# A change to a kernel

A Trainium2 kernel in raw Bass. Each change is traced through the code before it is run; then its result is given, and at the end why.

## The inputs

From the reference program:

~~~python
kernel_name = 'mk_seq_postln_d1_jaxref_r8_83b021'
~~~

The reference program's inputs, by name, type and shape:

~~~text
L0_attn_embeddings: float32 [8, 512, 128]
L0_attn_W_Q: float32 [128, 128]
L0_attn_W_K: float32 [128, 128]
L0_attn_W_V: float32 [128, 128]
L0_ffn_gate_w: float32 [128, 8]
L0_ffn_gate_b: float32 [8]
L0_ffn_w1: float32 [8, 128, 512]
L0_ffn_b1: float32 [8, 512]
L0_ffn_w2: float32 [8, 512, 128]
L0_ffn_b2: float32 [8, 128]
L0_ffn_ln_g: float32 [128]
L0_ffn_ln_b: float32 [128]
~~~

## The kernel

This version passes the check below. Parts that the changes do not touch are left out, as marked.

~~~python
from contextlib import ExitStack
import concourse.bass as bass
from concourse import mybir
F32 = mybir.dt.float32
F16 = mybir.dt.float16
BF16 = mybir.dt.bfloat16
I32 = mybir.dt.int32
U32 = mybir.dt.uint32
U8 = mybir.dt.uint8
ALU = mybir.AluOpType
ACT = mybir.ActivationFunctionType
AX = mybir.AxisListType
P = 128
GROUPS = (5, 3)
UNROLL = 8
LAG = 3
W1_LAG = 3
AHEAD = 2
PAUSE = 200
TEMPERATURE = 0.9
EPS = 1e-5
BSCALE = 64.0
MASKED = -1e30
RSQRT_MAGIC = float(0x5F3759DF)
def moe_block(nc, emb, W_Q, W_K, W_V, gate_w, gate_b, w1, b1, w2, b2, ln_g, ln_b, out):
    B, S, D = emb.shape
    E, _, F = w1.shape
    TB = S // P
    NT = B * TB
    N = NT * P
    FC = F // P
    TOPK = 2
    SCALE = float(D) ** -0.5
    G = len(GROUPS)
# ... lines 35 to 40 left out
    SLOTS = sum(region[g] * E + (E - 1) * P for g in range(G))
    J = sum(group_tiles)
    MOST_TILES = max(group_tiles)
    BODIES = -(-J // UNROLL)
    LAST = J - (BODIES - 1) * UNROLL
    BOUND = group_first[1] // UNROLL
    BLOCKS = 2 * E - 1
    ROW = D + 2
    GATE, BACK = D, D + 1
    slots = nc.dram_tensor("slots", [SLOTS, ROW], F32, kind="Internal").ap()
    returned = nc.dram_tensor("returned", [TOPK * N + G * BLOCKS * P, D], F32, kind="Internal").ap()
    ctx = ExitStack()
    with ctx:
        def sb(name, shape, dt=F32):
            return ctx.enter_context(nc.sbuf_tensor(name, shape, dt))
        def sem(name):
            return ctx.enter_context(nc.semaphore(name))
# ... lines 58 to 60 left out
        before = sb("before", [P, P], F16)
# ... lines 62 to 76 left out
        OFF = [P * i * (i + 1) // 2 for i in range(TB + 1)]
# ... lines 78 to 121 left out
        LO = 32
# ... lines 123 to 127 left out
        RING = 4
# ... lines 129 to 134 left out
        Y_RING = 16
        y = x[:, 0:Y_RING, :]
        SETS = []
# ... lines 138 to 145 left out
        bank = [ctx.enter_context(nc.psum_tensor(f"bank{i}", [P, 512], F32)) for i in range(8)]
# ... lines 147 to 150 left out
        const_ready = sem("const_ready")
# ... lines 152 to 194 left out
        NCONST, FIRST_CONST = 14 + len(SETS), 4
        UNITS = 3
        UNIT = [(0, 1), (2,), (3,)]
        block = ctx.enter_context(nc.Block())
        def xn(t):
            return rows[:, 0, t, 0:D]
        def returns_of(g):
            end = group_first[g] + group_tiles[g]
            return [16 * len(range(s, end, Y_RING)) for s in range(Y_RING)]
        LOAD_AT = group_first[1] + 14
        ADD_AT = group_first[1] + 7
        FINAL_AT = group_first[1] + 8
        UNITS_A_TILE = 2
        EARLY_TILES, LATE_TILES = (SETS[n][1] - SETS[n][0] for n in (0, 2))
        LATE_ACT = LATE_TILES // 4 * 2
        NORM_AT = ((0, 0, FINAL_AT + 7), (1, 0, FINAL_AT + 12), (0, 1, FINAL_AT + 18))
        @block.sync
        def _(sp):
            emb_t = emb.rearrange("b (t p) d -> b p t d", p=P)
            def load_x(b):
                sp.dma_start(x[:, b * TB:(b + 1) * TB, :], emb_t[b]).then_inc(x_loaded[b], 16)
            def copy_rows(b):
                tiles = slice(b * TB, (b + 1) * TB)
                sp.wait_ge(xn_ready, b + 1)
                sp.dma_start(rows[:, 1, tiles, 0:D], rows[:, 0, tiles, 0:D]).then_inc(rows_copied[b], 16)
            def fill_pads(g, e, at):
                sp.dma_start(slots[bass.ds(at, P), :], empty[:, g * BLOCKS + e, :]).then_inc(padded_out[g], 16)
            def pad_rows(g):
                _, at = nc.values_load_multi_w_load_instructions(
                    pad_at[0:1, g, :], engines=[mybir.EngineType.SP], min_val=0, max_val=SLOTS - P,
                    skip_runtime_bounds_check_because="a region has room for a tile behind its last row")
                return at
            def tile_rows(first, n):
                _, at = nc.values_load_multi_w_load_instructions(
                    row_of[0:1, bass.ds(first, n)], engines=[mybir.EngineType.SP], min_val=0, max_val=SLOTS - P,
                    skip_runtime_bounds_check_because="table_link() computes a tile's first row")
                return at
            def tile_experts(first, n):
                _, e = nc.values_load_multi_w_load_instructions(
                    expert_of[0:1, bass.ds(LAG + first, n)], engines=[mybir.EngineType.SP], min_val=0, max_val=E - 1,
                    skip_runtime_bounds_check_because="table_link() computes 0 .. E - 1")
                return e
            def load_w1(j, e):
                sp.wait_ge(h_psum, j - UNROLL + 1)
                sp.dma_start(w1_now[:, j % UNROLL, :], w1[bass.ds(e, 1)].rearrange("a p f -> (a p) f")).then_inc(w1_loaded[j % UNROLL], 16)
            def load_slots(s, at):
                sp.dma_start(slot_x[:, s, :], slots[bass.ds(at, P), :]).then_inc(slot_loaded[s], 16)
            def load_pair(n):
                t0, t1, _ = SETS[n]
                for k in range(TOPK):
                    sp.dma_start(pair[:, k, t0:t1, :],
                                 returned[k * N + t0 * P:k * N + t1 * P, :].rearrange("(p t) d -> p t d", p=P)).then_inc(pair_loaded[n], 16)
# ... lines 247 to 255 left out
            for r in (0, LO):
                sp.dma_start(bias_f[r:r + E, :], b2).then_inc(bias_loaded, 16)
            for b in range(3, B):
                load_x(b)
            for row, src in ((lng, ln_g), (lnb, ln_b)):
                sp.dma_start(row[:], src.rearrange("(a e) -> a e", a=1).broadcast_to([P, D])).then_inc(small_loaded, 16)
            for e in range(E):
                sp.dma_start(w1_all[:, e, :], w1[e]).then_inc(ew_loaded, 16)
                sp.dma_start(w2_all[:, e * FC * D:(e + 1) * FC * D].rearrange("p (c d) -> p c d", c=FC),
                             w2[e].rearrange("(c p) d -> p c d", p=P)).then_inc(ew_loaded, 16)
            sp.wait_ge(const_ready, NCONST)
            for g in range(G):
                first = region_0[g] + region[g] * E
                sp.dma_start(slots[first:first + (E - 1) * P, :].rearrange("(j p) w -> p j w", p=P),
                             empty[:, g * BLOCKS + E:(g + 1) * BLOCKS, :]).then_inc(emptied, 16)
            for b in range(group_b0[1]):
                copy_rows(b)
            copy_rows(group_b0[1])
            sp.wait_ge(numbers_ready, 1)
            for e, at in enumerate(pad_rows(0)):
                fill_pads(0, e, at)
            rest = list(range(group_b0[1] + 1, B))
            for b in rest[:-1]:
                copy_rows(b)
            sp.wait_ge(dispatched[0], 16 * TOPK * GROUPS[0] * TB)
            sp.wait_ge(padded_out[0], 16 * E)
            sp.wait_ge(emptied, 16 * G)
            for s, at in enumerate(tile_rows(0, UNROLL)):
                load_slots(s, at)
            copy_rows(rest[-1])
            def body(i, pads=()):
                tiles = LAST if isinstance(i, int) and i == BODIES - 1 else UNROLL
                at = tile_rows(i * UNROLL, tiles)
                late = isinstance(i, int) and i >= BOUND
                first_w1 = max(i * UNROLL - W1_LAG, BOUND * UNROLL) if late else 0
                experts = tile_experts(first_w1, i * UNROLL + tiles - W1_LAG - first_w1) if late else []
                for s in range(tiles):
                    j = i * UNROLL + s
                    sp.wait_ge(slot_read, j - (UNROLL - 1))
                    sp.sem_inc(wait_held, 1)
                    if isinstance(i, int) and j == group_first[1]:
                        sp.wait_ge(dispatched[1], 16 * TOPK * GROUPS[1] * TB)
                        sp.wait_ge(padded_out[1], 16 * E)
                    load_slots(s, at[s])
                    if late and j - W1_LAG >= BOUND * UNROLL:
                        load_w1(j - W1_LAG, experts[j - W1_LAG - first_w1])
                    if pads:
                        fill_pads(1, s, pads[s])
                    if isinstance(i, int):
                        for n, (t0, t1, g) in enumerate(SETS):
                            if g == 0 and j == LOAD_AT + 2 * n:
                                if n == 0:
                                    for r, done in enumerate(returns_of(0)):
                                        sp.wait_ge(y_returned[r], done)
                                load_pair(n)
# ... lines 311 to 314 left out
            for i in range(BOUND, BODIES):
                body(i)
            for k, e in enumerate(tile_experts(J - W1_LAG, W1_LAG)):
                load_w1(J - W1_LAG + k, e)
            for r, done in enumerate(returns_of(1)):
                sp.wait_ge(y_returned[r], done)
            for n, (t0, t1, g) in enumerate(SETS):
                if g == 1:
                    load_pair(n)
            out_p = out.rearrange("b (t p) d -> p (b t) d", p=P)
            for n, (t0, t1, _) in enumerate(SETS):
                sp.wait_ge(res_ready[n], (t1 - t0) // 2)
                sp.dma_start(out_p[:, t0:t1, :], pair[:, 1, t0:t1, :]).then_inc(stored, 16)
            sp.wait_ge(stored, 16 * len(SETS))
        @block.tensor
        def _(pe):
            def transpose_x(b):
                pe.wait_ge(x_loaded[b], 16)
                if b:
                    pe.wait_ge(v_ready, b)
                for t in range(TB):
                    m = nc.tensor.transpose(A0[:, t * P:(t + 1) * P], x[:, b * TB + t, :], ident[:])
                m.then_inc(xT_psum, 1)
            def project_g(b):
                pe.wait_ge(xT_ready, b + 1)
                nc.tensor.matmul(A0[:], mqk[:], xT[:], start=True, stop=True).then_inc(g_psum, 1)
            def project_v(b):
                pe.wait_ge(g_ready, b + 1)
                for t in range(TB):
                    m = nc.tensor.matmul(A0[:, t * P:(t + 1) * P], xT[:, t * P:(t + 1) * P], wv[:], start=True, stop=True)
                m.then_inc(v_psum, 1)
            def scores(b):
                pe.wait_ge(g_ready, b + 1)
                if b:
                    pe.wait_ge(probs_ready, b * UNITS)
                for u in range(UNITS):
                    for i in UNIT[u]:
                        nc.tensor.matmul(score[i], gT[:, i * P:(i + 1) * P], xT[:, 0:(i + 1) * P], start=True, stop=False)
                        m = nc.tensor.matmul(score[i][:, i * P:(i + 1) * P], ident_b[:], mask[:], start=False, stop=True)
                    m.then_inc(scores_psum, 1)
            def transpose_probs(b, u):
                bk = (T0, T1, T0)[u]
                pe.wait_ge(probs_ready, b * UNITS + (u + 1))
                if u == 2:
                    pe.wait_ge(pT_ready, b * UNITS + 1)
                elif u == 0 and b:
                    pe.wait_ge(pT_ready, b * UNITS)
                o0 = OFF[UNIT[u][0]]
                for i in UNIT[u]:
                    for j in range(i + 1):
                        o = OFF[i] + j * P
                        m = nc.tensor.transpose(bk[:, o - o0:o - o0 + P], probs[:, o:o + P], ident[:])
                m.then_inc(pT_psum, 1)
            def weigh_values(b, u):
                pe.wait_ge(pT_ready, b * UNITS + (u + 1))
                if u == 0:
                    pe.wait_ge(v_ready, b + 1)
                    if b:
                        pe.wait_ge(attn_read, b)
                for i in UNIT[u]:
                    for j in range(i + 1):
                        o = OFF[i] + j * P
                        m = nc.tensor.matmul(O[:, i * P:(i + 1) * P], probsT[:, o:o + P], v[:, j, :],
                                             start=(j == 0), stop=(j == i))
                if u == UNITS - 1:
                    m.then_inc(attn_psum, 1)
            def transpose_xn(b):
                pe.wait_ge(xn_ready, b + 1)
                if b:
                    pe.wait_ge(logits_read, b)
                    pe.wait_ge(route_read, b)
                else:
                    pe.wait_ge(b1_ready, 1)
                for t in range(TB):
                    m = nc.tensor.transpose(A1[:, t * P:(t + 1) * P], xn(b * TB + t), ident[:])
                m.then_inc(xnT_psum, 1)
            def gate(b):
                pe.wait_ge(xnT_ready, b + 1)
                if b == 0:
                    pe.wait_ge(gate_loaded, 32)
                for t in range(TB):
                    m = nc.tensor.matmul(A1[:, t * E:(t + 1) * E], xnT[:, t * P:(t + 1) * P], gw[:], start=True, stop=True)
                m.then_inc(logits_psum, 1)
            def prefix_sums(b):
                pe.wait_ge(both_ready, b + 1)
                where = prefix_psum
                nc.tensor.matmul(where, before[:], both[:, b % 2, :, :].rearrange("p t e -> p (t e)"), start=True, stop=False)
                for t in range(TB):
                    m = nc.tensor.matmul(where[:, (t + 1) * E:].rearrange("p (t e) -> p t e", e=E), ones_h[:],
                                         both[:, b % 2, t:t + 1, :].broadcast_to([P, TB - t, E]),
                                         start=False, stop=(t == TB - 1))
                m.then_inc(route_psum, 1)
            def step(b):
                if b < B - 1:
                    transpose_x(b + 1)
                transpose_probs(b, 0)
                transpose_probs(b, 1)
                if b < B - 1:
                    project_g(b + 1)
                if b > 1:
                    prefix_sums(b - 2)
                weigh_values(b, 0)
                transpose_probs(b, 2)
                weigh_values(b, 1)
                weigh_values(b, 2)
                if b < B - 1:
                    project_v(b + 1)
                if b:
                    transpose_xn(b - 1)
                if b < B - 1:
                    scores(b + 1)
                if b:
                    gate(b - 1)
            pe.wait_ge(const_ready, FIRST_CONST)
            pe.wait_ge(w_loaded, 48)
            nc.tensor.transpose(A1[:, 0:P], wq[:], ident[:])
            nc.tensor.transpose(A1[:, P:2 * P], wk[:], ident[:]).then_inc(wT_psum, 1)
            transpose_x(0)
            pe.wait_ge(wT_ready, 1)
            nc.tensor.matmul(A1[:, 2 * P:3 * P], wqkT[:, 0:P], wqkT[:, P:2 * P], start=True, stop=True).then_inc(m_psum, 1)
            pe.wait_ge(m_ready, 1)
            project_g(0)
            project_v(0)
            scores(0)
            pe.wait_ge(b1_loaded, 16)
            nc.tensor.transpose(A1[:, 0:E * FC], b1_rows[:], ident[0:E * FC, 0:E * FC]).then_inc(b1_psum, 1)
            for b in range(B):
                step(b)
            pe.wait_ge(ew_loaded, 16 * 2 * E)
            pe.wait_ge(const_ready, NCONST)
            pe.wait_ge(bias_ready, 5)
            pe.wait_ge(numbers_ready, 1)
# ... lines 447 to 449 left out
            def transpose_slots(i, s):
                pe.wait_ge(slot_loaded[s], i * 16 + 16)
                if not isinstance(i, int) or i or s > 1:
                    pe.wait_ge(slotT_ready, i * UNROLL + (s - 1))
                nc.tensor.transpose(psT[s % 2][:, 0:P], slot_x[:, s, 0:D], ident[:]).then_inc(slotT_psum, 1)
            def one_hot(e):
                return by_expert[:].bitcast(U8)[:, bass.ds(e[1], 2 * P)].bitcast(F16)
            def expand(i, s, late):
                pe.wait_ge(slotT_ready, i * UNROLL + (s + 1))
                if late:
                    pe.wait_ge(w1_loaded[s], (i - BOUND) * 16 + 16)
                else:
                    pe.wait_ge(w1_ready, i * UNROLL + (s + 1))
                if not isinstance(i, int) or i or s > 1:
                    pe.wait_ge(h_ready, i * UNROLL + (s - 1))
                for c in range(FC):
                    o, cols = psH[s][:, c * P:(c + 1) * P], slice(c * P, (c + 1) * P)
                    m = nc.tensor.matmul(o, w1_now[:, s, cols], slot_xT[:, s % RING, :], start=True, stop=True)
                m.then_inc(h_psum, 1)
            def contract(j, s, e):
                pe.wait_ge(h_ready, j + 1)
                if not isinstance(j, int) or j > 1:
                    pe.wait_ge(y_ready, j - 1)
                o = psY[s % 2][:, 0:D]
                nc.tensor.matmul(o, one_hot(e), bias[:], start=True, stop=False)
                for c in range(FC):
                    w2_c = w2_all[:].bitcast(U8)[:, 4 * c * D:][:, bass.ds(e[0], 4 * D)].bitcast(F32)
                    m = nc.tensor.matmul(o, h[:, s % RING, c * P:(c + 1) * P], w2_c, start=False, stop=(c == FC - 1))
                m.then_inc(y_psum, 1)
            def expert_numbers(first, n):
                _, e = nc.values_load_multi_w_load_instructions(expert_of[0:1, bass.ds(first, n)],
                                                                engines=[mybir.EngineType.PE], min_val=0, max_val=E - 1,
                                                                skip_runtime_bounds_check_because="table_link() computes 0 .. E - 1")
                return [(pe.snap(k * (4 * FC * D)), pe.snap(k * (2 * P))) for k in e]
            def body(i, first=False, late=False, last=False):
                tiles = LAST if last else UNROLL
                e = expert_numbers(i * UNROLL, tiles + LAG)
                for s in range(tiles):
                    if s + AHEAD < tiles:
                        transpose_slots(i, s + AHEAD)
                    elif not last:
                        transpose_slots(i + 1, s + AHEAD - UNROLL)
                    if not first or s >= LAG:
                        contract(i * UNROLL + s - LAG, (s - LAG) % UNROLL, e[s])
                    expand(i, s, late)
                    if first and s == 0:
                        prefix_sums(B - 2)
                    if first and s == 1:
                        transpose_xn(B - 1)
                    if first and s == 2:
                        gate(B - 1)
                    if first and s == 4:
                        prefix_sums(B - 1)
            for s in range(AHEAD):
                transpose_slots(0, s)
            body(0, first=True)
            with pe.Fori(1, BOUND) as i:
                body(i)
            pe.wait_ge(numbers_ready, 2)
            with pe.Fori(BOUND, BODIES - 1) as i:
                body(i, late=True)
            body(BODIES - 1, late=True, last=True)
            e = expert_numbers(J, LAG)
            for s in range(LAG):
                contract(J - LAG + s, (J - LAG + s) % UNROLL, e[s])
        @block.scalar
        def _(act):
            def copy_g(b):
                act.wait_ge(g_psum, b + 1)
                nc.scalar.activation(gT[:], A0[:], ACT.Copy).then_inc(g_ready, 1)
            def copy_v(b):
                act.wait_ge(v_psum, b + 1)
                nc.scalar.activation(v[:].rearrange("p t d -> p (t d)"), A0[:], ACT.Copy).then_inc(v_ready, 1)
            def copy_xnT(b):
                act.wait_ge(xnT_psum, b + 1)
                nc.scalar.activation(xnT[:], A1[:], ACT.Copy).then_inc(xnT_ready, 1)
            def copy_probsT(b, u):
                act.wait_ge(pT_psum, b * UNITS + (u + 1))
                a, n = OFF[UNIT[u][0]], OFF[UNIT[u][-1] + 1] - OFF[UNIT[u][0]]
                nc.scalar.activation(probsT[:, a:a + n], (T0, T1, T0)[u][:, 0:n], ACT.Copy).then_inc(pT_ready, 1)
            def normalise_x(b):
                act.wait_ge(rstd_ready, b + 1)
                for t in range(TB):
                    m = nc.scalar.activation(xn(b * TB + t), z[:, t, :], ACT.Identity, bias=shift[:, t:t + 1], scale=rstd[:, t:t + 1])
                m.then_inc(xn_ready, 1)
            def exponentials(b):
                for u in range(UNITS):
                    act.wait_ge(negmax_ready, b * UNITS + (u + 1))
                    for i in UNIT[u]:
                        col = slice(b * TB + i, b * TB + i + 1)
                        m = nc.scalar.activation(probs[:, OFF[i]:OFF[i + 1]], score[i], ACT.Exp,
                                                 bias=negmax[:, col], accum_out=rowsum[:, col])
                    m.then_inc(probs_ready, 1)
            def copy_xT(b):
                act.wait_ge(xT_psum, b + 1)
                nc.scalar.activation(xT[:], A0[:], ACT.Copy).then_inc(xT_ready, 1)
            def gate_tanh(b):
                tiles = slice(b * TB, (b + 1) * TB)
                act.wait_ge(gap_ready, b + 1)
                nc.scalar.activation(egap[:, tiles], gap[:, tiles], ACT.Tanh, scale=0.5 / TEMPERATURE).then_inc(egap_ready, 1)
            def step(b):
                if b < B - 1:
                    copy_xT(b + 1)
                copy_probsT(b, 0)
                copy_probsT(b, 1)
                if b < B - 1:
                    copy_g(b + 1)
                if b > 1:
                    gate_tanh(b - 2)
                copy_probsT(b, 2)
                if b:
                    normalise_x(b - 1)
                if b < B - 1:
                    copy_v(b + 1)
                if b:
                    copy_xnT(b - 1)
                if b < B - 1:
                    exponentials(b + 1)
            act.wait_ge(ones_ready, 1)
            nc.scalar.activation(egap[:, 0:1], ones[:, 0:1], ACT.Exp)
            act.wait_ge(wT_psum, 1)
            nc.scalar.activation(wqkT[:], A1[:, 0:2 * P], ACT.Copy).then_inc(wT_ready, 1)
            act.wait_ge(m_psum, 1)
            nc.scalar.activation(mqk[:], A1[:, 2 * P:3 * P], ACT.Copy, scale=SCALE).then_inc(m_ready, 1)
            copy_xT(0)
            copy_g(0)
            copy_v(0)
            exponentials(0)
            for b in range(B):
                step(b)
            def expert_numbers(first, n):
                _, e = nc.values_load_multi_w_load_instructions(expert_of[0:1, bass.ds(first, n)],
                                                                engines=[mybir.EngineType.Activation], min_val=0, max_val=E - 1,
                                                                skip_runtime_bounds_check_because="table_link() computes 0 .. E - 1")
                return e
            def take_w1(s, e):
                nc.scalar.activation(w1_now[:, s % UNROLL, :], w1_all[:, bass.ds(e, 1), :].rearrange("p a f -> p (a f)"),
                                     ACT.Copy).then_inc(w1_ready, 1)
            def gelu(j, s, first):
                act.wait_ge(h_psum, j + 1)
                for c in range(FC):
                    cols = slice(c * P, (c + 1) * P)
                    m = nc.scalar.activation(h[:, s % RING, cols], psH[s][:, cols], ACT.Gelu,
                                             bias=b1_cols[:, c:][:, bass.ds(first, 1)])
                m.then_inc(h_ready, 1)
            def normalise(n, second, first, end):
                t0 = SETS[n][0]
                act.wait_ge(moments_ready[n], second + 1)
                for t in range(t0 + first, t0 + end, 2):
                    for k in (t, t + 1):
                        m = nc.scalar.activation(pair[:, 1, k, :], pair[:, 0, k, :], ACT.Identity,
                                                 bias=sum_shift[:, k:k + 1], scale=sum_rstd[:, k:k + 1])
                    m.then_inc(res_ready[n] if second else normed[n], 1)
            def body(i, first=False, last=False):
                tiles = LAST if last else UNROLL
                late = isinstance(i, int) and i >= BOUND
                n = tiles + AHEAD if not isinstance(i, int) or i < BOUND - 1 else tiles
                e = expert_numbers(i * UNROLL + LAG, n)
                for s in range(tiles):
                    if not late and s + AHEAD < n:
                        take_w1(s + AHEAD, e[s + AHEAD])
                    gelu(i * UNROLL + s, s, act.snap(e[s] * FC))
                    if first and s == 1:
                        copy_xnT(B - 1)
                    if first and s == 3:
                        gate_tanh(B - 1)
                    if isinstance(i, int):
                        for k, second, at in NORM_AT:
                            if 0 <= 2 * (i * UNROLL + s - at) < EARLY_TILES:
                                normalise(k, second, 2 * (i * UNROLL + s - at), 2 * (i * UNROLL + s - at) + 2)
            act.wait_ge(ew_loaded, 16 * 2 * E)
            act.wait_ge(b1_ready, 1)
            act.wait_ge(numbers_ready, 1)
            for s, e in enumerate(expert_numbers(LAG, AHEAD)):
                take_w1(s, e)
            normalise_x(B - 1)
            gate_tanh(B - 2)
            nc.scalar.activation(unused[:], ones[:, 0:1], ACT.Gelu)
            body(0, first=True)
            with act.Fori(1, BOUND - 1) as i:
                body(i)
            act.wait_ge(numbers_ready, 2)
            for i in range(BOUND - 1, BODIES):
                body(i, last=(i == BODIES - 1))
            for n, second, at in NORM_AT:
                done = max(0, min(2 * (J - at), EARLY_TILES))
                if done < EARLY_TILES:
                    normalise(n, second, done, EARLY_TILES)
# ... lines 638 to 643 left out
        def _(dve):
            vec = nc.vector
            def maxima(b):
                for u in range(UNITS):
                    dve.wait_ge(scores_psum, b * UNITS + (u + 1))
                    for i in UNIT[u]:
                        m = vec.reduce_max(negmax[:, b * TB + i:b * TB + i + 1], score[i], AX.X, negate=True)
                    m.then_inc(negmax_ready, 1)
            def residual(b):
                dve.wait_ge(attn_psum, b + 1)
                vec.reciprocal(rinv[:], rowsum[:, b * TB:(b + 1) * TB])
                dve.drain()
                if b:
                    dve.wait_ge(xn_ready, b)
                for t in range(TB):
                    m = vec.scalar_tensor_tensor(out=z[:, t, :], in0=O[:, t * P:(t + 1) * P], scalar=rinv[:, t:t + 1],
                                                 in1=x[:, b * TB + t, :], op0=ALU.mult, op1=ALU.add)
                m.then_inc(attn_read, 1)
            def rsqrt_step(i, r, variance, tmp):
                if i == 0:
                    vec.tensor_scalar(r.bitcast(I32), variance.bitcast(I32), -0.5, RSQRT_MAGIC, ALU.mult, ALU.add)
                elif i in (1, 5):
                    vec.tensor_tensor(tmp, r, r, ALU.mult)
                elif i == 2:
                    vec.tensor_tensor(tmp, tmp, variance, ALU.mult)
                elif i == 3:
                    vec.scalar_tensor_tensor(out=tmp, in0=tmp, scalar=-10.0 / 3.0, in1=tmp, op0=ALU.add, op1=ALU.mult)
                elif i == 4:
                    vec.scalar_tensor_tensor(out=r, in0=tmp, scalar=5.0, in1=r, op0=ALU.add, op1=ALU.mult)
                elif i == 6:
                    vec.scalar_tensor_tensor(out=tmp, in0=tmp, scalar=-0.5 * 0.375 ** 3, in1=variance, op0=ALU.mult, op1=ALU.mult)
                else:
                    vec.scalar_tensor_tensor(out=r, in0=tmp, scalar=1.5 * 0.375, in1=r, op0=ALU.add, op1=ALU.mult)
            def norm_and_choose(b, norm=True, choose=True):
                c = b - 1
                ctiles, buf = slice(c * TB, (c + 1) * TB), c % 2
                if norm:
                    dve.wait_ge(attn_read, b + 1)
                    for t in range(TB):
                        vec.bn_stats(stats[:, t, :], z[:, t, :])
                if choose:
                    dve.wait_ge(logits_psum, b)
                    vec.tensor_tensor(logits[:], A1[:, 0:TB * E].rearrange("p (t e) -> p t e", t=TB),
                                      gb[:].rearrange("p (a e) -> p a e", a=1).broadcast_to([P, TB, E]), ALU.add).then_inc(logits_read, 1)
                dve.drain()
                if norm:
                    for t in range(TB):
                        vec.bn_aggr(moments[:, t, :], stats[:, t, :])
                if choose:
                    for t in range(TB):
                        vec.max(top[:, t, :], logits[:, t, :])
                dve.drain()
                if norm:
                    vec.tensor_scalar(var[:].rearrange("p (t a) -> p t a", a=1), moments[:, :, 1:2], EPS, None, ALU.add)
                if choose:
                    for t in range(TB):
                        vec.max_index(topi[:, t, :], top[:, t, :], logits[:, t, :])
                    vec.tensor_tensor(gap[:, ctiles].rearrange("p (t a) -> p t a", a=1), top[:, :, 1:2], top[:, :, 0:1],
                                      ALU.subtract).then_inc(gap_ready, 1)
                dve.drain()
                if norm:
                    rsqrt_step(0, rstd[:], var[:], square[:])
                if choose:
                    for k in range(TOPK):
                        vec.tensor_tensor(chosen[:, buf, k, :, :],
                                          expert_id[:].rearrange("p (a e) -> p a e", a=1).broadcast_to([P, TB, E]),
                                          topi[:, :, k:k + 1].broadcast_to([P, TB, E]), ALU.is_equal)
                if norm:
                    dve.drain()
                    rsqrt_step(1, rstd[:], var[:], square[:])
                if choose:
                    if not norm:
                        dve.drain()
                    vec.tensor_tensor(both[:, buf, 0:TB, :], chosen[:, buf, 0, :, :], chosen[:, buf, 1, :, :], ALU.add).then_inc(both_ready, 1)
                if norm:
                    for i in range(2, 8):
                        dve.drain()
                        rsqrt_step(i, rstd[:], var[:], square[:])
                    dve.drain()
                    vec.scalar_tensor_tensor(out=shift[:].rearrange("p (t a) -> p t a", a=1), in0=moments[:, :, 0:1], scalar=-1.0,
                                             in1=rstd[:].rearrange("p (t a) -> p t a", a=1), op0=ALU.mult, op1=ALU.mult).then_inc(rstd_ready, 1)
            ROUTE_LINKS = 4
            def route_link(b, q):
                g = 0 if b < group_b0[1] else 1
                tiles, buf = slice(b * TB, (b + 1) * TB), b % 2
                so_far = first_place[:, g, :] if b == group_b0[g] else running[:, buf, :]
                if q == 0:
                    dve.wait_ge(route_psum, b + 1)
                    vec.tensor_tensor(place[:].rearrange("p (t e) -> p t e", e=E),
                                      prefix_psum[:, 0:TB * E].rearrange("p (t e) -> p t e", e=E),
                                      so_far.rearrange("p (a e) -> p a e", a=1).broadcast_to([P, TB, E]), ALU.add)
                    vec.tensor_tensor(running[:, 1 - buf, :], prefix_psum[:, TB * E:], so_far, ALU.add).then_inc(route_read, 1)
                elif q == 1:
                    vec.tensor_tensor(picked_place[:], place[:].rearrange("p (a m) -> p a m", a=1).broadcast_to([P, TOPK, TB * E]),
                                      chosen[:, buf, :, :, :].rearrange("p k t e -> p k (t e)"), ALU.mult)
                elif q == 2:
                    vec.tensor_reduce(slot_f[:], picked_place[:].rearrange("p k (t e) -> p (k t) e", e=E), AX.X, ALU.add)
                    dve.wait_ge(egap_ready, b + 1)
                    vec.tensor_scalar(rows[:, 0, tiles, GATE], egap[:, tiles], -0.5, 0.5, ALU.mult, ALU.add)
                else:
                    vec.tensor_copy(slot_of[:, b, :], slot_f[:])
                    vec.tensor_scalar(rows[:, 1, tiles, GATE], egap[:, tiles], 0.5, 0.5, ALU.mult, ALU.add).then_inc(dispatch_ready, 1)
            TABLE_LINKS = 8
            def table_link(g, q):
# ... lines 748 to 752 left out
                    vec.tensor_copy(pad_at[:, g, :], done)
                elif q == 1:
                    vec.tensor_scalar(padded_i[:], count[:], float(P - 1), None, ALU.add)
                elif q == 2:
                    vec.tensor_scalar(padded_i[:], padded_i[:], -P, None, ALU.bitwise_and)
                elif q == 3:
                    vec.tensor_copy(padded[:], padded_i[:])
                elif q == 4:
                    vec.tensor_tensor_scan(ends[:], ones[0:1, :], padded[:], 0.0, ALU.mult, ALU.add)
                    vec.tensor_scalar(skip[:], padded[:], -1.0, float(region[g]), ALU.mult, ALU.add)
                elif q == 5:
                    vec.tensor_tensor(passed[:, 0:nt, :],
                                      tile_start[:, 0:nt].rearrange("p (t a) -> p t a", a=1).broadcast_to([1, nt, E]),
                                      ends[:].rearrange(by_tile, a=1).broadcast_to([1, nt, E]), ALU.is_ge)
                elif q == 6:
                    vec.tensor_reduce(passed_n[:, 0:nt], passed[:, 0:nt, :], AX.X, ALU.add)
                    vec.tensor_tensor(skipped[:, 0:nt, :], passed[:, 0:nt, :],
                                      skip[:].rearrange(by_tile, a=1).broadcast_to([1, nt, E]), ALU.mult)
                else:
                    vec.tensor_scalar(expert_of[:, LAG + j0:LAG + j0 + nt], passed_n[:, 0:nt], float(E - 1), None, ALU.min)
                    vec.tensor_reduce(skipped_n[:, 0:nt], skipped[:, 0:nt, :], AX.X, ALU.add)
                    dve.drain()
                    vec.tensor_tensor(row_of[:, j0:j0 + nt], skipped_n[:, 0:nt], tile_row[:, g, 0:nt], ALU.add).then_inc(numbers_ready, 1)
            def step(b):
                if b > 1:
                    for q in range(ROUTE_LINKS):
                        route_link(b - 2, q)
                        dve.drain()
                    if b - 2 == group_b0[1] - 1:
                        for q in range(TABLE_LINKS):
                            table_link(0, q)
                            dve.drain()
                residual(b)
                if b < B - 1:
                    maxima(b + 1)
                norm_and_choose(b, choose=b > 0)
            def split_biases():
                dve.wait_ge(bias_loaded, 32)
                low = slice(LO, LO + E)
                vec.tensor_scalar(bias_f[low, :], bias_f[low, :], BSCALE, None, ALU.mult).then_inc(bias_ready, 1)
                vec.tensor_scalar(bias[0:E, :], bias_f[0:E, :], BSCALE, None, ALU.mult).then_inc(bias_ready, 1)
                dve.wait_ge(bias_ready, 2)
                vec.tensor_copy(bias_t[low, :], bias_f[low, :]).then_inc(bias_ready, 1)
                dve.wait_ge(bias_ready, 3)
                vec.tensor_tensor(bias[low, :], bias_f[low, :], bias_t[low, :], ALU.subtract).then_inc(bias_ready, 2)
            vec.memset(both[:], 0.0)
            vec.memset(ones[:], 1.0).then_inc(ones_ready, 1)
            dve.wait_ge(ones_ready, 1)
            maxima(0)
            dve.wait_ge(b1_psum, 1)
            vec.tensor_copy(b1_cols[:], A1[:, 0:E * FC]).then_inc(b1_ready, 1)
            step(0)
            dve.wait_ge(gate_loaded, 32)
            dve.wait_ge(const_ready, NCONST)
            step(1)
            split_biases()
            for b in range(2, B):
                step(b)
            def copy_slots(j, s):
                dve.wait_ge(slotT_psum, j + 1)
                vec.tensor_copy(slot_back[:, bass.ds(j, 1)], slot_x[:, s % UNROLL, BACK:ROW])
                vec.tensor_copy(slot_gate[:, s % UNROLL:s % UNROLL + 1], slot_x[:, s % UNROLL, GATE:BACK]).then_inc(slot_read, 1)
                vec.tensor_copy(slot_xT[:, s % RING, :], psT[s % 2][:, 0:P]).then_inc(slotT_ready, 1)
            def weigh(i, s):
                dve.wait_ge(y_psum, i * UNROLL + (s + 1))
                j = i * UNROLL + s
                if j >= Y_RING:
                    dve.wait_ge(y_returned[j % Y_RING], 16 * (j // Y_RING))
                vec.tensor_scalar(y[:, j % Y_RING, :], psY[s % 2][:, 0:D], slot_gate[:, s:s + 1], None, ALU.mult).then_inc(y_ready, 1)
            def set_stats(n, first, end):
                t0 = SETS[n][0]
                for t in range(t0 + first, t0 + end):
                    vec.bn_stats(sum_stats[:, t, :], pair[:, 0, t, :])
            def set_moments(n):
                t0, t1, _ = SETS[n]
                for t in range(t0, t1):
                    vec.bn_aggr(sum_moments[:, t, :], sum_stats[:, t, :])
            def set_rstd(n, third):
                t0, t1, _ = SETS[n]
                rstd_, var_, tmp_ = sum_rstd[:, t0:t1], sum_var[:, t0:t1], sum_tmp[:, t0:t1]
                one = "p (t a) -> p t a"
                if third == 0:
                    vec.tensor_scalar(var_.rearrange(one, a=1), sum_moments[:, t0:t1, 1:2], EPS, None, ALU.add)
                    dve.drain()
                for q in ((0, 1), (2, 3, 4), (5, 6, 7))[third]:
# ... lines 838 to 843 left out
            def times_ln_g(n, first, end):
                t0 = SETS[n][0]
                z_ = pair[:, 1, t0 + first:t0 + end, :]
                vec.tensor_tensor(z_, z_, lng[:].rearrange("p (a d) -> p a d", a=1).broadcast_to([P, end - first, D]), ALU.mult)
            def plus_residual(n, first, end):
                t0 = SETS[n][0]
                tiles = slice(t0 + first, t0 + end)
                vec.tensor_tensor(pair[:, 0, tiles, :], pair[:, 1, tiles, :], rows[:, 0, tiles, 0:D], ALU.add)
            HEAD, REST = 9, 13
            EARLY_UNITS = 2 + 2 * (HEAD + REST)
            def early_unit(u):
# ... lines 855 to 863 left out
                second = u >= 2 * HEAD
                n, q = divmod(u - 2 * HEAD, REST) if second else divmod(u, HEAD)
                if second and q < 4:
                    first, end = ((0, half), (half, EARLY_TILES))[q % 2]
# ... lines 868 to 870 left out
                    if q < 2:
                        dve.wait_ge(normed[n], -(-end // 2))
                        times_ln_g(n, first, end)
                    else:
                        plus_residual(n, first, end)
                else:
                    q -= 4 if second else 0
                    if q < 5:
# ... lines 879 to 885 left out
            def moments_of(n):
                set_stats(n, 0, LATE_TILES)
                dve.drain()
                set_moments(n)
                dve.drain()
                for third in range(3):
                    set_rstd(n, third)
            def gain_and_residual(n):
                dve.wait_ge(normed[n], LATE_TILES // 2)
                times_ln_g(n, 0, LATE_TILES)
                dve.drain()
                plus_residual(n, 0, LATE_TILES)
                dve.drain()
            def late_sets():
# ... lines 900 to 917 left out
                m.then_inc(res_ready[3], (LATE_TILES - LATE_ACT) // 2)
            def body(i, first=False, last=False):
                for s in range(LAST if last else UNROLL):
                    if not last or s + AHEAD < LAST:
                        copy_slots(i * UNROLL + s + AHEAD, s + AHEAD)
                    if s >= LAG:
                        weigh(i, s - LAG)
                    elif not first:
                        weigh(i - 1, s - LAG + UNROLL)
                    if first and s == 2:
                        norm_and_choose(B, norm=False)
                    if first and s in (5, 6):
                        for q in (2 * s - 10, 2 * s - 9):
                            dve.drain()
                            route_link(B - 1, q)
                    if isinstance(i, int) and i == 1:
                        dve.drain()
                        table_link(1, s)
                    if isinstance(i, int):
                        for k in range(UNITS_A_TILE):
                            u = (i * UNROLL + s - FINAL_AT) * UNITS_A_TILE + k
                            if 0 <= u < EARLY_UNITS:
                                early_unit(u)
# ... lines 941 to 954 left out
        def _(pool):
# ... lines 956 to 961 left out
            g_.affine_select(out=ident[:], in_=ident[:], compare_op=ALU.not_equal, fill=1.0, base=0,
                             pattern=[[-1, P]], channel_multiplier=1).then_inc(const_ready, 1)
            g_.affine_select(out=mask[:], in_=mask[:], compare_op=ALU.is_ge, fill=MASKED, base=0,
                             pattern=[[-1, P]], channel_multiplier=1).then_inc(const_ready, 1)
            g_.memset(before[:], 1.0).then_inc(const_ready, 1)
            pool.wait_ge(const_ready, 3)
            g_.tensor_copy(ident_b[:], ident[:]).then_inc(const_ready, 1)
            g_.affine_select(out=before[:], in_=before[:], compare_op=ALU.is_gt, fill=0.0, base=0,
                             pattern=[[1, P]], channel_multiplier=-1).then_inc(const_ready, 1)
            g_.memset(ones_h[:], 1.0).then_inc(const_ready, 1)
            small = dict(channel_multiplier=0, allow_small_or_imprecise_dtypes=True)
            g_.iota(expert_id[:], [[1, E]], base=0, **small).then_inc(const_ready, 1)
            g_.iota(tile_start[:], [[P, MOST_TILES]], base=0, **small).then_inc(const_ready, 1)
            for k in range(G):
                g_.iota(first_place[:, k, :], [[region[k], E]], base=region_0[k], **small).then_inc(const_ready if k else made, 1)
            for k in range(G):
                g_.iota(tile_row[:, k, :], [[P, MOST_TILES]], base=region_0[k], **small).then_inc(const_ready if k else made, 1)
            for t0, t1, _ in SETS:
                g_.iota(rows[:, :, t0:t1, BACK], [[N, TOPK], [1, t1 - t0]], base=t0 * P, channel_multiplier=t1 - t0,
                        allow_small_or_imprecise_dtypes=True).then_inc(const_ready, 1)
            g_.memset(expert_of[:], 0).then_inc(const_ready, 1)
            g_.memset(bias[:], 0.0).then_inc(const_ready, 1)
            g_.memset(empty[:], 0.0).then_inc(made, 1)
            g_.memset(by_expert[:], 0.0).then_inc(made, 1)
            pool.wait_ge(made, 6)
            g_.iota(empty[:, :, BACK], [[P, G * BLOCKS]], base=TOPK * N, channel_multiplier=1,
                    allow_small_or_imprecise_dtypes=True).then_inc(const_ready, 1)
            hot = by_expert[:].rearrange("p (e m) -> p e m", e=E)
            g_.affine_select(out=hot, in_=hot, compare_op=ALU.not_equal, fill=1.0 / BSCALE, base=0,
                             pattern=[[-1, E], [0, P]], channel_multiplier=1).then_inc(made, 1)
            pool.wait_ge(made, 7)
            g_.affine_select(out=hot, in_=hot, compare_op=ALU.not_equal, fill=1.0 / BSCALE, base=-LO,
                             pattern=[[-1, E], [0, P]], channel_multiplier=1).then_inc(const_ready, 1)
            RETURNS_AHEAD = 3
            def pause(n):
                g_.memset(pause_out[:], 0.0).then_inc(paused, 1)
                pool.wait_ge(paused, n)
            def dispatch(b, t):
                for k in range(TOPK):
                    pause((b * TB + t) * TOPK + k + 1 + (RETURNS_AHEAD if b == B - 1 else 0))
                    c = k * TB + t
                    g_.indirect_dma_start(slots, bass.IndirectOffsetOnAxis(ap=slot_of[:, b, c:c + 1], axis=0),
                                          rows[:, k, b * TB + t, :], None).then_inc(dispatched[0 if b < group_b0[1] else 1], 16)
            def give_back(j):
                if j < J - 4:
                    pause(NT * TOPK + j + 1 if j >= RETURNS_AHEAD else NT * TOPK - TB * TOPK + j + 1)
                pool.wait_ge(y_ready, j + 1)
                g_.indirect_dma_start(returned, bass.IndirectOffsetOnAxis(ap=slot_back[:, j:j + 1], axis=0),
                                      y[:, j % Y_RING, :], None).then_inc(y_returned[j % Y_RING], 16)
            def add_ln_b(g):
                pool.wait_ge(dispatched[g], 16 * TOPK * GROUPS[g] * TB)
                for b in range(group_b0[g], group_b0[g] + GROUPS[g]):
                    x1 = rows[:, 0, b * TB:(b + 1) * TB, 0:D]
                    m = g_.tensor_tensor(x1, x1, lnb[:].rearrange("p (a d) -> p a d", a=1).broadcast_to([P, TB, D]), ALU.add)
                m.then_inc(x1_ready, 1)
            def add_pair(n):
                t0, t1, _ = SETS[n]
                pool.wait_ge(pair_loaded[n], 16 * TOPK)
                g_.tensor_tensor(pair[:, 0, t0:t1, :], pair[:, 0, t0:t1, :], pair[:, 1, t0:t1, :], ALU.add).then_inc(added[n], 1)
# ... lines 1021 to 1038 left out
_INS = ["L0_attn_embeddings", "L0_attn_W_Q", "L0_attn_W_K", "L0_attn_W_V", "L0_ffn_gate_w", "L0_ffn_gate_b",
        "L0_ffn_w1", "L0_ffn_b1", "L0_ffn_w2", "L0_ffn_b2", "L0_ffn_ln_g", "L0_ffn_ln_b"]
def kernel(**inputs):
# ... lines 1042 to 1047 left out
    for name in _INS:
        a = _np.ascontiguousarray(inputs[name])
        arrays[f"in_{name}_dram"] = a
        args.append(nc.dram_tensor(f"in_{name}_dram", a.shape, _mybir.dt.from_np(a.dtype), kind="ExternalInput").ap())
    shape = arrays["in_L0_attn_embeddings_dram"].shape
    args.append(nc.dram_tensor("out_0_dram", shape, _mybir.dt.float32, kind="ExternalOutput").ap())
# ... lines 1054 to 1057 left out
~~~

## The check

Each version is built for the chip and then run in the instruction-level simulator with its race detector on. The run must end, and the outputs must be finite and agree with the reference within bounds. A version can fail by a data race, a semaphore race, a deadlock, NaN or inf, wrong values, a read of memory that it has not written, or a refusal by the build. The simulator fills memory that was never written with NaN and refuses most reads of bytes that still belong to an earlier tile.

## Change 1, to the kernel above

~~~diff
--- before.py
+++ after.py
@@ -277,10 +277,11 @@
             rest = list(range(group_b0[1] + 1, B))
             for b in rest[:-1]:
                 copy_rows(b)
+            first_rows = tile_rows(0, UNROLL)
             sp.wait_ge(dispatched[0], 16 * TOPK * GROUPS[0] * TB)
             sp.wait_ge(padded_out[0], 16 * E)
             sp.wait_ge(emptied, 16 * G)
-            for s, at in enumerate(tile_rows(0, UNROLL)):
+            for s, at in enumerate(first_rows):
                 load_slots(s, at)
             copy_rows(rest[-1])
             def body(i, pads=()):
@@ -411,10 +412,12 @@
                 transpose_probs(b, 1)
                 if b < B - 1:
                     project_g(b + 1)
-                if b > 1:
-                    prefix_sums(b - 2)
+                if b == 1:
+                    prefix_sums(0)
                 weigh_values(b, 0)
                 transpose_probs(b, 2)
+                if b > 2:
+                    prefix_sums(b - 2)
                 weigh_values(b, 1)
                 weigh_values(b, 2)
                 if b < B - 1:
@@ -674,13 +677,15 @@
                     vec.scalar_tensor_tensor(out=tmp, in0=tmp, scalar=-0.5 * 0.375 ** 3, in1=variance, op0=ALU.mult, op1=ALU.mult)
                 else:
                     vec.scalar_tensor_tensor(out=r, in0=tmp, scalar=1.5 * 0.375, in1=r, op0=ALU.add, op1=ALU.mult)
-            def norm_and_choose(b, norm=True, choose=True):
+            def norm_and_choose(b, norm=True, choose=True, route=None):
                 c = b - 1
                 ctiles, buf = slice(c * TB, (c + 1) * TB), c % 2
                 if norm:
                     dve.wait_ge(attn_read, b + 1)
                     for t in range(TB):
                         vec.bn_stats(stats[:, t, :], z[:, t, :])
+                if route is not None:
+                    route_link(route, 0)
                 if choose:
                     dve.wait_ge(logits_psum, b)
                     vec.tensor_tensor(logits[:], A1[:, 0:TB * E].rearrange("p (t e) -> p t e", t=TB),
@@ -689,12 +694,16 @@
                 if norm:
                     for t in range(TB):
                         vec.bn_aggr(moments[:, t, :], stats[:, t, :])
+                if route is not None:
+                    route_link(route, 1)
                 if choose:
                     for t in range(TB):
                         vec.max(top[:, t, :], logits[:, t, :])
                 dve.drain()
                 if norm:
                     vec.tensor_scalar(var[:].rearrange("p (t a) -> p t a", a=1), moments[:, :, 1:2], EPS, None, ALU.add)
+                if route is not None:
+                    route_link(route, 2)
                 if choose:
                     for t in range(TB):
                         vec.max_index(topi[:, t, :], top[:, t, :], logits[:, t, :])
@@ -708,6 +717,8 @@
                         vec.tensor_tensor(chosen[:, buf, k, :, :],
                                           expert_id[:].rearrange("p (a e) -> p a e", a=1).broadcast_to([P, TB, E]),
                                           topi[:, :, k:k + 1].broadcast_to([P, TB, E]), ALU.is_equal)
+                if route is not None:
+                    route_link(route, 3)
                 if norm:
                     dve.drain()
                     rsqrt_step(1, rstd[:], var[:], square[:])
@@ -774,7 +785,7 @@
                     dve.drain()
                     vec.tensor_tensor(row_of[:, j0:j0 + nt], skipped_n[:, 0:nt], tile_row[:, g, 0:nt], ALU.add).then_inc(numbers_ready, 1)
             def step(b):
-                if b > 1:
+                if b > 2:
                     for q in range(ROUTE_LINKS):
                         route_link(b - 2, q)
                         dve.drain()
@@ -785,7 +796,9 @@
                 residual(b)
                 if b < B - 1:
                     maxima(b + 1)
-                norm_and_choose(b, choose=b > 0)
+                if b == 1:
+                    norm_and_choose(1, norm=False)
+                norm_and_choose(b, choose=b > 1, route=0 if b == 1 else None)
             def split_biases():
                 dve.wait_ge(bias_loaded, 32)
                 low = slice(LO, LO + E)
@@ -799,14 +812,13 @@
             vec.memset(ones[:], 1.0).then_inc(ones_ready, 1)
             dve.wait_ge(ones_ready, 1)
             maxima(0)
+            dve.wait_ge(const_ready, NCONST)
+            split_biases()
             dve.wait_ge(b1_psum, 1)
             vec.tensor_copy(b1_cols[:], A1[:, 0:E * FC]).then_inc(b1_ready, 1)
             step(0)
             dve.wait_ge(gate_loaded, 32)
-            dve.wait_ge(const_ready, NCONST)
-            step(1)
-            split_biases()
-            for b in range(2, B):
+            for b in range(1, B):
                 step(b)
             def copy_slots(j, s):
                 dve.wait_ge(slotT_psum, j + 1)
~~~

### Trace

1. The hunks, in order.
   - SP: `first_rows = tile_rows(0, UNROLL)` moves above the waits on `dispatched[0]`, `padded_out[0]` and `emptied`. It reads `row_of`.
   - PE `step`: `prefix_sums(b - 2)` for b > 1 becomes `prefix_sums(0)` at b == 1 in the old place, and `prefix_sums(b - 2)` for b > 2 after `transpose_probs(b, 2)`. It touches `both`, `prefix_psum`, `both_ready`, `route_psum`.
   - DVE `norm_and_choose`: a `route` argument places `route_link(route, 0..3)` among its stages. It touches `place`, `running`, `picked_place`, `slot_f`, `slot_of`, `rows[..., GATE]`, and waits on `route_psum` and `egap_ready`.
   - DVE `step`: route links at the top now need b > 2. At b == 1 there is `norm_and_choose(1, norm=False)`, then a norm-only call with `route=0`.
   - DVE start: the `const_ready` wait and `split_biases()` move ahead of the `b1_psum` wait. The loop becomes `range(1, B)`.

2. SP hunk. Does the load of `row_of` come before its write? The only printed write is `vec.tensor_tensor(row_of[:, j0:j0 + nt], ...).then_inc(numbers_ready, 1)`, and SP has already passed `sp.wait_ge(numbers_ready, 1)` before `pad_rows(0)`. The first eight entries belong to group 0, which the first `table_link(0, 7)` fills. The moved load is ordered by that wait. The slot data itself is still loaded after the three waits.

3. PE hunk, counting calls, with B = 5 + 3 = 8.
   - Step 1 issues prefix 0 and step 2 issues none.
   - Steps 3 to 7 issue prefixes 1 to 5.
   - `body(0, first=True)` issues 6 and 7.
   - Each batch is therefore issued once and in order, so the `route_psum` counts 1 to 8 still match `dve.wait_ge(route_psum, b + 1)`.

4. When can prefix 0 start? `prefix_sums(0)` begins with `pe.wait_ge(both_ready, 1)`. The printed increment of `both_ready` is on `vec.tensor_tensor(both[:, buf, 0:TB, :], ...).then_inc(both_ready, 1)` in `norm_and_choose` under `choose`. The first call with `choose` true is `norm_and_choose(1, norm=False)` in DVE step 1: step 0 passes `choose=b > 1`, which is false. The opening `vec.memset(both[:], 0.0)` carries no increment. So the first `both_ready` comes from DVE step 1.

5. What does that call need? With b = 1 it executes `dve.wait_ge(logits_psum, b)`, which is `logits_psum` >= 1. `logits_psum` is incremented in `gate`: `m.then_inc(logits_psum, 1)`. PE calls `gate(b - 1)` as the last line of `step(b)` under `if b:`, so `gate(0)` is the last thing in PE step 1. The only other printed call is `gate(B - 1)` in `body`, far later.
   - PE step 1 in order: `transpose_x(2)`, `transpose_probs(1, 0)`, `transpose_probs(1, 1)`, `project_g(2)`, `prefix_sums(0)`, `weigh_values(1, 0)`, `transpose_probs(1, 2)`, `weigh_values(1, 1)`, `weigh_values(1, 2)`, `project_v(2)`, `transpose_xn(0)`, `scores(2)`, `gate(0)`.
   - The wait for `both_ready` stands in fifth place and the producer of its cause in last place.

6. Could PE get past the blocked wait to `gate(0)`? The wait is an instruction in PE's own stream. The Trainium skill's TensorE page says that matmuls run in program order and that only a weight load is pulled ahead, so the matmuls of `gate(0)` cannot overtake `pe.wait_ge(both_ready, 1)`. PE waits for DVE, DVE waits for `logits_psum`, and that waits for PE.

7. Does DVE even reach the `logits_psum` wait? DVE step 1 starts with `residual(1)`, whose first line is `dve.wait_ge(attn_psum, b + 1)`, that is `attn_psum` >= 2. The second increment is in PE `weigh_values(1, 2)`, under `u == UNITS - 1`, also after `prefix_sums(0)`. So a shorter cycle closes first: PE at `both_ready` >= 1 with `attn_psum` at 1, and DVE at `attn_psum` >= 2 with `both_ready` at 0. Either cycle suffices alone.

8. Contrast with the old position: prefix 0 was issued in PE step 2, after `gate(0)` at the end of step 1, and DVE produced `both` for batch 0 in its step 1. The move to step 1 puts it one whole step before its input. Later batches are safe on this count: prefix 1 in PE step 3 follows `gate(1)` in step 2.

9. Does anything fail before PE step 1? The moved start of DVE runs first. `split_biases` waits `bias_loaded` 32, from two SP loads issued ahead of any printed SP wait on DVE (lines 247 to 255 are left out). `const_ready` >= NCONST comes from Pool's constants; the printed ones wait only on Pool's own `const_ready` and `made`. `bias` is written after its memset, which is among the counted constants. The `bias_ready` waits inside are unchanged, and the increments before the waits at 2 and 3 total exactly those values. `b1_cols` is still copied after `b1_psum`. `maxima(0)` precedes all this, so ACT's `exponentials(0)` is fed.

10. Route links in `norm_and_choose(1, ..., route=0)`: link 0, drain, link 1, drain, link 2, drain, link 3, so each chain read follows a drain. Link 2 waits `egap_ready` >= 1 from `gate_tanh(0)` in ACT step 2. ACT reaches it once PE step 2's early work runs, whose `negmax` comes from `maxima(2)`, issued before this call. That wait would close, but the queue never gets there because of step 7. `table_link` at `b - 2 == group_b0[1] - 1` falls at b = 6, still within b > 2; parts of its body are left out and nothing here rests on them.

11. Operands and space: no new buffer, tag or operand shape appears; the moved operations are the same ones on the same engines.

12. Weighing: the cycle of step 7 is reached on every schedule, early in the run, by lines that are all printed. The start-up changes of step 9 come before it and show no unordered access. The expected first failure is a hang, with PE held at `both_ready` >= 1 inside `prefix_sums(0)` of step 1 and DVE held at `attn_psum` >= 2 in `residual(1)`.

Verdict before the run: it deadlocks (chance of passing: 2 in 100).

### Result

The version deadlocked.

~~~text
DeadlockException: Deadlock detected!
simulate(): machine quiescent with 28 timeline(s) still parked — deadlock:
  core 0 I-1263: parked on SemWait { wait: SyncWait { sync_type: semaphore, id: 148, ant_name: Some("both_ready"), wait_mode: sem_ge_imm, wait_value: Some(1), wait_reg: None }, receive_overhead_ns: 29 }
  core 0 I-2921: parked on SemWait { wait: SyncWait { sync_type: semaphore, id: 128, ant_name: Some("pT_psum"), wait_mode: sem_ge_imm, wait_value: Some(6), wait_reg: None }, receive_overhead_ns: 8 }
[cut]
~~~

## Trying a fix

Step 7 found this cycle. I-1263 is PE's `both_ready` >= 1 in step 1; I-2921 is ACT's `copy_probsT(1, 2)`, whose `pT_psum` 6 PE would issue after that wait. Prefix 0 must follow `gate(0)`, hence PE step 2, before `transpose_xn(1)` needs `route_read`.

~~~diff
--- before.py
+++ after.py
@@ -413,5 +413,5 @@
                 if b < B - 1:
                     project_g(b + 1)
-                if b == 1:
+                if b == 2:
                     prefix_sums(0)
                 weigh_values(b, 0)
~~~

PE ends step 1 with `gate(0)`, so DVE raises `both_ready` in its step 1. PE step 2 then issues prefix 0 before anything that needs `rstd_ready` 2, and ACT step 2 reaches `gate_tanh(0)` before `normalise_x(1)`, so links 0 and 2 both clear. Batches stay in order and counts hold. The remaining risk is a hidden fault in the moved start or in left-out PSUM aliases; it looks small. Chance of passing: 90 in 100.

The patched version passed the check.

The run confirms that the cycle is gone with every other line of the change kept; it tests no hunk alone, and the patched version was not run on a chip. The patch cures the fault and gives up only prefix 0's issue in PE step 1. "hence PE step 2" is too strict: directly after `gate(0)` in step 1 also follows both producers. The forecast's "left-out PSUM aliases" stay unread.

## Why change 1 failed

The rule comes from the code: a wait must not precede, on its own queue, work that its increment depends on. The starting kernel kept it by issuing prefix 0 at b == 2, after the whole of PE step 1. A chip would hang too, since the Trainium skill's TensorE page keeps matmuls in program order.

The trace in hindsight. Step 7 decided it, and steps 4 to 6 supply its parts. The printed part of the message shows the waits of PE and ACT; DVE's wait for `attn_psum` >= 2 is not in it and follows from the code. Step 8's "one whole step before its input" overstates: the input comes from DVE step 1 and hangs on `gate(0)` at the end of the same PE step.

Step 9 rests partly on left-out SP and Pool lines. The patched version keeps the early `split_biases()`, the early `tile_rows` and the route links inside `norm_and_choose`, so the simulator accepts those together. Its pass also bears out step 10: the wait on `egap_ready` closes with `gate_tanh(0)` left where it was in ACT step 2.

To carry over. When an in-order engine's work is issued earlier in its queue, trace the producer of each wait it opens with back through the other engines, and check that none of that chain depends on work later in the same queue.
